# A change to a kernel

A Trainium2 kernel in raw Bass for eight cores. Each change is traced through the code before it is run; then its result is given, and at the end why.

## The inputs

From the reference program:

~~~python
kernel_name = 'mk_conv_seq_d4_conv_nchw512_r2_236206'
~~~

The reference program's inputs, by name, type and shape, before any split over the cores:

~~~text
x: float32 [8, 256, 32, 32]
L0_conv_gn_w: float32 [256]
L0_conv_gn_b: float32 [256]
L0_conv_wq: float32 [256, 256]
L0_conv_bq: float32 [256]
L0_conv_wk: float32 [256, 256]
L0_conv_bk: float32 [256]
L0_conv_wv: float32 [256, 256]
L0_conv_bv: float32 [256]
L0_conv_wp: float32 [256, 256]
L0_conv_bp: float32 [256]
L1_conv_gn_gamma: float32 [256]
L1_conv_gn_beta: float32 [256]
L1_conv_wq: float32 [256, 256]
L1_conv_bq: float32 [256]
L1_conv_wk: float32 [256, 256]
L1_conv_bk: float32 [256]
L1_conv_wv: float32 [256, 256]
L1_conv_bv: float32 [256]
L1_conv_wp: float32 [256, 256]
L1_conv_bp: float32 [256]
L2_conv_Wq: float32 [32, 256]
L2_conv_bq: float32 [32]
L2_conv_Wk: float32 [32, 256]
L2_conv_bk: float32 [32]
L2_conv_Wv: float32 [256, 256]
L2_conv_bv: float32 [256]
L2_conv_gamma: float32 [1]
L3_conv_w_proj: float32 [256, 768]
L3_conv_b_proj: float32 [768]
L3_conv_w_out: float32 [256, 256]
L3_conv_b_out: float32 [256]
~~~

## The kernel

This version passes the check below. Parts that the changes do not touch are left out, as marked.

~~~python
from contextlib import ExitStack
import concourse.bass as bass
from concourse import mybir
F32 = mybir.dt.float32
F32R = mybir.dt.float32r
ALU = mybir.AluOpType
ACT = mybir.ActivationFunctionType
AX_X = mybir.AxisListType.X
CORES = 8
P = 128
C = 256
CT = C // P
N = 1024
NT = N // P
CH = 512
NCH = N // CH
TCH = CH // P
GROUPS = 32
GN_EPS = 1e-6
D = 32
H = 8
HG = P // D
NG = H // HG
ST = 3 * D
SCALE_C = float(C) ** -0.5
SCALE_D = float(D) ** -0.5
DMA = 16
VW = C + 2
BLK = NG * NCH
STEPS3 = BLK * NT
RING3 = 3
PB3 = 5
PAIRS = HG * TCH
SINGLES = NCH * PAIRS
STEP_MAX = SINGLES // NT
LEAD = 4
MAX_FIRST = 4
PV_BANK, DEN_BANK, MAX_BANK = 3, 4, 5
MAX_BANKS = 3
SUM_AT = 4
DIVIDE_AT = 3
DIVIDE_PARTS = 4
ROWS_AT = 4
PROJ_AT = 7
STACKS = [("q", 0, (0,)), ("k", 0, (0,)), ("k", 0, (1,)), ("q", 0, (1,)), ("k", 1, (0, 1)), ("q", 1, (0, 1))]
POOL_STACK = 3
POOL_HEADS = 2
LAG = (2, 2, 3)
EARLY2 = {5: ((0, range(0, 3)),), 6: ((0, range(3, 6)),), 7: ((0, range(6, 8)), (1, range(0, 8)))}
SMALL = {}
for _l in range(2):
    for _name in ("gn_w", "gn_b", "bq", "bk", "bv", "bp"):
        SMALL[_l, _name] = (len(SMALL) * CT, CT)
_at = len(SMALL) * CT
for _key, _width in (((2, "bv"), CT), ((2, "gamma"), 1), ((2, "bq"), 1), ((2, "bk"), 1), ((3, "b"), 3 * NG), ((3, "b_out"), CT)):
    SMALL[_key] = (_at, _width)
    _at += _width
NS = _at
def build(nc, x, consts, small_dram, w_gn, w2, w3, out):
    ctx = ExitStack()
    with ctx:
        def sb(name, shape, dt=F32):
            return ctx.enter_context(nc.sbuf_tensor(name, shape, dt))
        def sem(name):
            return ctx.enter_context(nc.semaphore(name))
        def sems(name, n):
            return [sem(f"{name}{i}") for i in range(n)]
        banks = ctx.enter_context(nc.psum_tensor("banks", [P, 8, CH], F32))
# ... lines 69 to 73 left out
        PB = 3
# ... lines 75 to 99 left out
        def col(l, name):
            at, width = SMALL[l, name]
            return small[:, at:at + width]
# ... lines 103 to 116 left out
        probs3 = [h.rearrange("p t n -> p (t n)"), probs[:, 0:2, :].rearrange("p b n -> p (b n)"), raw23[:, 0:HG * CH],
                  sb("probs3a", [P, HG * CH]), sb("probs3b", [P, HG * CH])]
        probs3 = [b.rearrange("p (h n) -> p h n", h=HG) for b in probs3]
# ... lines 120 to 132 left out
        u_bias_done, o_bias_made, o_bias_done = (sems(n, 2) for n in ("u_bias_done", "o_bias_made", "o_bias_done"))
        out_b_made, out_b_done = sem("out_b_made"), sem("out_b_done")
        gamma_done, ob2_done = sem("gamma_done"), sem("ob2_done")
        w2_hi, w2_lo, w3_hi, w3_lo = sem("w2_hi"), sem("w2_lo"), sem("w3_hi"), sem("w3_lo")
        chain = sem("chain")
        stats_made = sem("stats_made")
        mv_made, gmean_made, gvar_in, gvar_made, ve_made, rstd_made, norm_made = (
            sems(n, 2) for n in ("mv_made", "gmean_made", "gvar_in", "gvar_made", "ve_made", "rstd_made", "norm_made"))
        h_made = sems("h_made", 2)
        hi_done, lo_done = sems("hi_done", 4), sems("lo_done", 4)
        u_made, u_hi_done, u_lo_done = sems("u_made", 3), sems("u_hi_done", 3), sems("u_lo_done", 3)
        v_made, v_hi_done, v_lo_done, t_made = sems("v_made", 3), sems("v_hi_done", 3), sems("v_lo_done", 3), sems("t_made", 2)
        s_made, bias_set, exp_done, rden_done, p_done = (sems(n, 3) for n in ("s_made", "bias_set", "exp_done", "rden_done", "p_done"))
        turn_made, turned_hi, turned_lo = sems("turn_made", 3), sems("turned_hi", 3), sems("turned_lo", 3)
        acc_made, x_new = sems("acc_made", 3), sems("x_new", 3)
        unit_made, unit_hi, unit_full, unit_lo = sem("unit_made"), sem("unit_hi"), sem("unit_full"), sem("unit_lo")
        stacked, pool_stacked, ones_placed = sems("stacked", len(STACKS)), sem("pool_stacked"), sem("ones_placed")
        first_made, first_done = sem("first_made"), sem("first_done")
        max3_made, max3_done, head_max_made, rows_made, rows_done = (sem(n) for n in ("max3_made", "max3_done", "head_max_made", "rows_made", "rows_done"))
        rows_placed = sems("rows_placed", BLK)
        ring3_full, ring3_free, pv3_made, pv3_copied = sem("ring3_full"), sem("ring3_free"), sem("pv3_made"), sem("pv3_copied")
        sum3_done, sum3_used, den3_made = sem("sum3_done"), sem("sum3_used"), sem("den3_made")
        inverted, heads_div, proj_made, out_done, stored = (sem(n) for n in ("inverted", "heads_div", "proj_made", "out_done", "stored"))
        def tile(t):
            return slice(t * P, (t + 1) * P)
        def chunk(ch):
            return slice(ch * CH, (ch + 1) * CH)
        def pair(first):
            return banks[:, first:first + 2, :].rearrange("p a n -> p (a n)")
        def value_banks(j2):
            return 4 + 2 * (j2 % 2)
        def turned_half(part, it, half):
            return turned[:, it // TCH, part, half * TCH:(half + 1) * TCH, tile(it % TCH)]
        def turn_bank(half):
            return banks[:, 4 + half, :].rearrange("p (j n) -> p j n", n=P)
        def halves_turned(it, half):
            return NCH * it + half + 1
        VW_BANK = 4
        BIAS_BANK, BIAS = 6, 8
        FILLER_BANK, FILLERS = 3, (26, 3)
        O_BIAS_BANK = 7
        UNITS = [("q", 0, 0), ("k", 0, 0), ("v", 0, 0), ("v", 0, 1), ("k", 0, 1), ("q", 0, 1),
                 ("q", 1, 0), ("k", 1, 0), ("v", 0, 2), ("v", 0, 3), ("k", 1, 1), ("q", 1, 1)]
        UNIT_BANKS = (0, 1, 6, 7)
        BESIDE = 2
        LATE = 1
        FIRST_BANK = 2
        START3 = [("unit", 2), ("unit", 3), ("unit", 4), ("unit", 5), ("first", 0), ("unit", 6), ("first", 1), ("unit", 7), ("first", 2),
                  ("unit", 8), ("first", 3), ("unit", 9), ("unit", 10)]
        def unit_bank(n):
            return banks[:, UNIT_BANKS[n % len(UNIT_BANKS)], :]
        def qk_before(n):
            return sum(kind != "v" for kind, _, _ in UNITS[:n])
        def unit_whole(k):
            return probs3[PB3 - 1][:, k % HG, :]
        def stack_of(kind, g, ch):
            n = [k == kind and of == g and ch in chunks for k, of, chunks in STACKS].index(True)
            return stacked[n], 3 * DMA * (HG - POOL_HEADS if n == POOL_STACK else HG)
        def unit_index(kind, g, ch):
            return UNITS.index((kind, g, ch))
        RING = []
# ... lines 194 to 197 left out
        def ring(*use):
            n = RING.index(use)
            return n, banks[:, RING_BANK[n], :]
        def ring_before(use):
            return max((n + 1 for n in range(use) if RING_BANK[n] == RING_BANK[use]), default=0)
        def maxima_before(s):
            return min(MAX_FIRST + (STEP_MAX + 2) * s, STEP_MAX * (s + LEAD), (BLK - 1) * SINGLES)
        def maxima_by(s):
            return range(maxima_before(s), maxima_before(s + 1))
        WIDE_FROM = min(s for s in range(STEPS3) if maxima_before(s) == (BLK - 1) * SINGLES) + 1
        four_from = RING.index(("score", WIDE_FROM, 0))
        RING_BANK = [n % RING3 if n < four_from else (MAX_BANK, 0, 1, 2)[(n - four_from) % 4] for n in range(len(RING))]
        def max_bank(c):
            return banks[:, MAX_BANK + c % MAX_BANKS, :]
        def row_bank(n):
            return (ring("rows", n, 0)[1] if n else banks[:, PV_BANK, :])[0:PAIRS, 0:P]
        def proj_bank(t):
            return banks[:, MAX_BANK + 1 + t, :]
        def rows_turned(n):
            return (ring3_full, ring("rows", n, 0)[0] + 1) if n else (rows_made, 1)
        def rows_copied(n):
            return (ring3_free, ring("rows", n, 0)[0] + 1) if n else (rows_done, 1)
        def sum_pairs(s):
            return range((s - SUM_AT) // 2, (s - SUM_AT) // 2 + 1) if s >= SUM_AT and s % 2 == 0 else range(0)
        def stack(eng, n, of_group, done):
            kind, g, chunks = STACKS[n]
            part = "qk".index(kind)
            lo_row, at = (2, 1)[part], slice(chunks[0] * CH, (chunks[-1] + 1) * CH)
            eng.wait_ge(unit_lo, qk_before(unit_index(kind, g, chunks[-1]) + 1))
            for hd in of_group:
                for r in range(3):
                    src = qk3[g][part][r == lo_row][D * hd:D * (hd + 1), at]
                    dst = stacks[g][part][D * r:D * (r + 1), chunks[0]:chunks[-1] + 1, hd, :]
                    src = src.rearrange("p (c n) -> p c n", n=CH)
                    eng.dma_start(dst.bitcast(F32), src.bitcast(F32)).then_inc(done, DMA)
        block = ctx.enter_context(nc.Block())
        @block.sync
        def _(sp):
            for t in range(CT):
                sp.dma_start(xa[:, t, :], x[:, t, :]).then_inc(x_loaded[t], DMA)
            sp.dma_start(raw[:, 0, 0:2], w_gn[0][:, 0:2]).then_inc(wqk_loaded[0], DMA)
            sp.dma_start(raw[:, 0, 2:4], w_gn[0][:, 2:4]).then_inc(wvp_loaded[0], DMA)
# ... lines 240 to 246 left out
            def place_rows(n):
                sp.wait_ge(*rows_copied(n))
                dst = stacks[n // NCH][0][ST:ST + 1, n % NCH, :, :].rearrange("p h (t q) -> p (h t) q", q=P)
                sp.dma_start(dst.bitcast(F32), max_rows[n % 2].bitcast(F32)).then_inc(rows_placed[n], DMA)
# ... lines 251 to 264 left out
        def _(pe):
            mm = nc.tensor.matmul
            def mm3(dst, lhs, rhs, first, last):
                for n, (i, j) in enumerate(((0, 0), (0, 1), (1, 0))):
                    ins = mm(dst, lhs[i], rhs[j], start=first and n == 0, stop=last and n == 2)
                return ins
            def halves(both, *at):
                return [b[at] for b in both]
            full = slice(0, P)
            h_both, u_both, v_both = (h_hi, h_lo), (u_hi, u_lo), (v_hi, v_lo)
            def make_u_weights(l):
                pe.wait_ge(wqk_loaded[l], DMA)
                if l:
                    pe.wait_ge(exp_done[l - 1], NT)
                for t in range(CT):
                    for m in range(CT):
                        ins = mm(banks[:, 0, t * C:(t + 1) * C], raw[:, l, 0, m, tile(t)], raw[:, l, 1, m, :], start=m == 0, stop=m == CT - 1)
                ins.then_inc(uw_made[l], 1)
            def make_v_weights(l, t):
                if t == 0:
                    pe.wait_ge(wvp_loaded[l], DMA)
                for m in range(CT):
                    mm(banks[:, VW_BANK + t, 0:C], raw[:, l, 2, m, tile(t)], raw[:, l, 3, m, :], start=m == 0, stop=m == CT - 1)
            def make_v_weights_bias(l, t):
                for m in range(CT):
                    ins = mm(banks[:, VW_BANK + t, C:VW], raw[:, l, 0, m, tile(t)], col(l, "bk")[:, m:m + 1].to_broadcast([P, VW - C]), start=m == 0, stop=m == CT - 1)
                ins.then_inc(vw_made[l], 1)
            def make_u_bias(l):
                pe.wait_ge(bq_wide_set, l + 1)
                for t in range(CT):
                    for m in range(CT):
                        mm(banks[:, BIAS_BANK, BIAS + t:BIAS + t + 1], raw[:, l, 1, m, tile(t)], col(l, "bq")[:, m:m + 1], start=m == 0, stop=m == CT - 1)
                for m in range(CT):
                    ins = mm(banks[:, BIAS_BANK, BIAS + CT:BIAS + CT + 1], bq_wide[:, l, m, :], col(l, "bk")[:, m:m + 1], start=m == 0, stop=m == CT - 1)
                ins.then_inc(u_bias_made[l], 1)
            def make_o_bias(l):
                pe.wait_ge(v_lo_done[l], 4)
                for t in range(CT):
                    for m in range(CT):
                        ins = mm(banks[:, O_BIAS_BANK, t:t + 1], raw[:, l, 3, m, tile(t)], col(l, "bv")[:, m:m + 1], start=m == 0, stop=m == CT - 1)
                ins.then_inc(o_bias_made[l], 1)
            def make_out_bias():
                pe.wait_ge(out_w_loaded, DMA)
                pe.wait_ge(v_lo_done[2], 1)
                for t in range(CT):
                    for g in range(NG):
                        ins = mm(banks[:, VW_BANK, t:t + 1], out_w[:, g, tile(t)], col(3, "b")[:, 2 * NG + g:2 * NG + g + 1], start=g == 0, stop=g == NG - 1)
                ins.then_inc(out_b_made, 1)
            def group_mean(l):
                pe.wait_ge(mv_made[l], CT)
                mm(banks[:, 6, 0:CT], gmean, mv[:, :, 0], start=True, stop=True).then_inc(gmean_made[l], 1)
            def group_variance(l):
                pe.wait_ge(gvar_in[l], 1)
                mm(banks[:, 7, 0:CT], gmean, vv[:, :], start=True, stop=True).then_inc(gvar_made[l], 1)
# ... lines 319 to 371 left out
            def turn(l, it):
                pe.wait_ge(p_done[l], it + 1)
                for half in range(NCH):
                    if it == 0:
                        pe.wait_ge(v_lo_done[l], 3)
                    else:
                        pe.wait_ge(turned_lo[l], halves_turned(it - 1, half))
                    for j in range(TCH):
                        ins = nc.tensor.transpose(turn_bank(half)[:, j, :], probs[:, it % PB, tile(half * TCH + j)], ident)
                    ins.then_inc(turn_made[l], 1)
# ... lines 382 to 443 left out
            def keep_busy(count):
                for _ in range(count):
                    mm(banks[:, FILLER_BANK, :], filler[:, 0:P], filler, start=True, stop=True)
# ... lines 447 to 466 left out
            def convolve3(n):
                kind, g, at = UNITS[n]
                dst = unit_bank(n)
                pe.wait_ge(lo_done[3], CT * ((at if kind != "v" else at // 2) + 1))
                if n == 0:
                    pe.wait_ge(w3_lo, 3)
# ... lines 473 to 486 left out
                ins.then_inc(unit_made, 1)
            def first_maxima(half, t):
                pe.wait_ge(unit_hi, 1 + unit_index("k", 0, half))
                if half or t:
                    pe.wait_ge(first_done, NCH * (half * TCH + t))
                for hd in range(HG):
                    rows = slice(D * hd, D * (hd + 1))
                    ins = mm(banks[:, FIRST_BANK + hd, :], qk3[0][0][0][rows, tile(t)], qk3[0][1][0][rows, chunk(half)], start=True, stop=True)
                    if hd % 2:
                        ins.then_inc(first_made, 1)
            def row_max3(c):
                n, m = 1 + c // SINGLES, c % SINGLES
                hd, t, half = m // (NCH * TCH), m // NCH % TCH, m % NCH
                g, ch = n // NCH, n % NCH
                if m == 0:
                    pe.wait_ge(*stack_of("q", g, ch))
                    pe.wait_ge(pool_stacked, 3 * POOL_HEADS * DMA)
                    for key_chunk in range(NCH):
                        pe.wait_ge(*stack_of("k", g, key_chunk))
                if c == 0:
                    pe.wait_ge(first_done, 2 * NCH * TCH)
                    pe.wait_ge(unit_hi, len(UNITS))
                    pe.wait_ge(unit_full, qk_before(len(UNITS)))
                if c >= MAX_BANKS:
                    pe.wait_ge(max3_done, c - MAX_BANKS + 1)
                mm(max_bank(c), stacks[g][0][0:ST, ch, hd, tile(t)], stacks[g][1][0:ST, half, hd, :], start=True, stop=True).then_inc(max3_made, 1)
            def turn_max3(n):
                pe.wait_ge(head_max_made, n + 1)
                if n:
                    pe.wait_ge(ring3_free, ring_before(ring("rows", n, 0)[0]))
                mm(row_bank(n), head_max[:, n, :], ident, start=True, stop=True).then_inc(rows_turned(n)[0], 1)
            def score3(s, hd):
                n = s // NT
                g, ch, jt = n // NCH, n % NCH, s % NT
                if jt == 0 and hd == 0:
                    if n == 0:
                        pe.wait_ge(unit_full, qk_before(len(UNITS)))
                        pe.wait_ge(unit_hi, len(UNITS))
                        pe.wait_ge(first_done, 2 * NCH * TCH)
                        pe.wait_ge(*stack_of("q", 0, 0))
# ... lines 527 to 532 left out
                if before:
                    pe.wait_ge(ring3_free, before)
                if use == four_from:
                    pe.wait_ge(max3_done, (BLK - 1) * SINGLES)
                mm(dst, stacks[g][1][0:ST + 1, jt // TCH, hd, tile(jt % TCH)], stacks[g][0][0:ST + 1, ch, hd, :], start=True, stop=True).then_inc(ring3_full, 1)
            def weigh3(s):
                n, jt = s // NT, s % NT
                pe.wait_ge(ring3_free, ring("score", s, HG - 1)[0] + 1)
                if s == 0:
                    pe.wait_ge(rows_done, 1)
                if jt == 0 and n:
                    pe.wait_ge(pv3_copied, n)
                for hd in range(HG):
                    ins = mm(banks[D * hd:D * (hd + 1), PV_BANK, :], v3[:, jt, (n // NCH * HG + hd) * D:(n // NCH * HG + hd + 1) * D],
                             probs3[s % PB3][:, hd, :], start=jt == 0, stop=jt == NT - 1)
                ins.then_inc(pv3_made, 1)
            def add_denominators(s, first, last):
                for hd in range(HG):
                    ins = mm(banks[D * hd:D * (hd + 1), DEN_BANK, :], ones[:, :], probs3[s % PB3][:, hd, :], start=first, stop=last)
                return ins
            def denominators(k):
                n, at = k // (NT // 2), k % (NT // 2)
                pe.wait_ge(sum3_done, k + 1)
                if at == 0 and n:
                    pe.wait_ge(inverted, (DIVIDE_PARTS - 1) * (n - 1) + 1)
                ins = add_denominators(2 * k, at == 0, at == NT // 2 - 1)
                ins.then_inc(sum3_used, 1)
            def project(ch, t, groups):
                pe.wait_ge(heads_div, groups[-1] * NCH + ch + 1)
                if ch:
                    pe.wait_ge(out_done, t + 1)
                elif t == 0:
                    pe.wait_ge(max3_done, (BLK - 1) * SINGLES)
                for group in groups:
                    ins = mm(proj_bank(t), out_w[:, group, tile(t)], heads[:, group, chunk(ch)], start=group == 0, stop=group == NG - 1)
                if groups[-1] == NG - 1:
                    ins.then_inc(proj_made, 1)
            weigh(2, 1, 0, range(NT // 2))
            for n in range(BESIDE):
                convolve3(n)
            weigh(2, 1, 0, range(NT // 2, NT))
            first_maxima(0, 0)
            weigh(2, 1, 1, range(3))
            first_maxima(0, 1)
# ... lines 577 to 583 left out
                else:
                    first_maxima(1, n)
            turn_max3(0)
            for n in range(len(UNITS) - LATE, len(UNITS)):
                convolve3(n)
            for c in range(maxima_before(0)):
                row_max3(c)
            for s in range(STEPS3):
                n, jt = s // NT, s % NT
                maxima = list(maxima_by(s))
                for hd in range(HG):
                    score3(s, hd)
                    for c in maxima[hd:hd + 1]:
                        row_max3(c)
                for c in maxima[HG:]:
                    row_max3(c)
                if s:
                    weigh3(s - 1)
                for k in sum_pairs(s):
                    denominators(k)
                if jt == ROWS_AT and n + 1 < BLK:
                    turn_max3(n + 1)
                if n == BLK - 1 and jt == PROJ_AT:
                    for t in range(CT):
                        project(0, t, range(NG))
            for t in range(CT):
                project(1, t, range(1))
            denominators(STEPS3 // 2 - 2)
            add_denominators(STEPS3 - 2, False, False)
            pe.wait_ge(ring3_free, ring("score", STEPS3 - 1, HG - 1)[0] + 1)
            add_denominators(STEPS3 - 1, False, True).then_inc(den3_made, 1)
            weigh3(STEPS3 - 1)
            for t in range(CT):
                project(1, t, range(1, NG))
        @block.scalar
        def _(act):
            run = nc.scalar.activation
            act.dma_start(small[:, :], small_dram).then_inc(small_loaded, DMA)
            act.dma_start(ident_mean[:, :, :], consts).then_inc(consts_loaded, DMA)
            def split_u_weights(l):
                act.wait_ge(uw_made[l], 1)
                run(u_w[0].rearrange("p t c -> p (t c)"), banks[:, 0, :], ACT.Copy).then_inc(uw_hi_done[l], 1)
            def split_v_weights(l):
                act.wait_ge(vw_made[l], CT)
                run(v_w[0][:, :, :], banks[:, VW_BANK:VW_BANK + CT, 0:VW], ACT.Copy).then_inc(vw_hi_done[l], 1)
            def normalise(l, ch):
                act.wait_ge(norm_made[l], 1)
                for t in range(CT):
                    run(h_hi[:, t, chunk(ch)], xa[:, t, chunk(ch)], ACT.Identity, bias=gn_t[:, t:t + 1], scale=gn_s[:, t:t + 1]).then_inc(hi_done[l], 1)
            def split_input(l, ch, tiles=range(CT)):
                for t in tiles:
                    act.wait_ge(x_new[l - 1], CT * ch + t + 1)
                    run(h_hi[:, t, chunk(ch)], xa[:, t, chunk(ch)], ACT.Copy).then_inc(hi_done[l], 1)
            def split_u(l, k):
                which, ch = k % 2, k // 2
                act.wait_ge(u_made[l], k + 1)
                if l < 2:
                    if k == 0:
                        act.wait_ge(u_bias_done[l], 1)
                    run(u_hi[:, which, chunk(ch)], banks[:, k, :], ACT.Identity, bias=u_b[:, l, which:which + 1]).then_inc(u_hi_done[l], 1)
                else:
                    run((q2, k2)[which][:, chunk(ch)], banks[0:ST, k, :], ACT.Identity, bias=col(2, ("bq", "bk")[which])[0:ST, :]).then_inc(u_hi_done[l], 1)
            def split_values(l, j2):
                act.wait_ge(v_made[l], j2 + 1)
                first = value_banks(j2)
                run(v_hi[:, 2 * j2:2 * j2 + 2, :], banks[:, first:first + 2, 0:C], ACT.Copy).then_inc(v_hi_done[l], 1)
            def exps(l, it):
                act.wait_ge(bias_set[l], it + 1)
                if it >= PB:
                    act.wait_ge(turn_made[l], halves_turned(it - PB, NCH - 1))
                run(probs[:, it % PB, :], pair(2 * (it % 2)), ACT.Exp, bias=bias[:, it:it + 1], scale=SCALE_C if l < 2 else 1.0,
                    accum_out=den[:, it:it + 1]).then_inc(exp_done[l], 1)
            def split_turned(l, it):
                for half in range(NCH):
                    act.wait_ge(turn_made[l], halves_turned(it, half))
                    run(turned_half(0, it, half), turn_bank(half), ACT.Copy).then_inc(turned_hi[l], 1)
            def attend(l):
                if l < 2:
# ... lines 662 to 693 left out
            attend(0)
            act.wait_ge(w2_loaded, DMA)
            run(qk_w2[0].rearrange("p a t c -> p (a t c)"), raw_qk2, ACT.Copy).then_inc(w2_hi, 1)
            act.wait_ge(gamma_done, 1)
            run(v_w2[0].rearrange("p t c -> p (t c)"), gamma_wv, ACT.Copy).then_inc(w2_hi, 1)
            split_u_weights(1)
# ... lines 700 to 702 left out
            split_input(2, 0)
            act.wait_ge(w3_loaded, DMA)
            for part in range(3):
                run(w_qkv3[0][:, part], raw3[:, part], ACT.Copy).then_inc(w3_hi, 1)
# ... lines 707 to 709 left out
            def unit_high(n):
                kind, g, at = UNITS[n]
                act.wait_ge(unit_made, n + 1)
                if kind == "v":
                    run(v3[:, 2 * at:2 * at + 2, :].rearrange("p t c -> p (t c)"), unit_bank(n), ACT.Copy).then_inc(unit_hi, 1)
                else:
                    part = "qk".index(kind)
                    run(qk3[g][part][0][:, chunk(at)], unit_bank(n), ACT.Identity, bias=col(3, "b")[:, part * NG + g:part * NG + g + 1]).then_inc(unit_hi, 1)
            def unit_entire(n):
                kind, g, at = UNITS[n]
                if kind == "v":
                    return
                part, k = "qk".index(kind), qk_before(n)
                if k >= HG:
                    act.wait_ge(unit_lo, k - HG + 1)
                run(unit_whole(k), unit_bank(n), ACT.Identity, bias=col(3, "b")[:, part * NG + g:part * NG + g + 1]).then_inc(unit_full, 1)
            def copy_rows(n):
                act.wait_ge(*rows_turned(n))
                if n >= 2:
                    act.wait_ge(rows_placed[n - 2], DMA)
                run(max_rows[n % 2], row_bank(n), ACT.Copy, scale=-1.0).then_inc(rows_copied(n)[0], 1)
            def exp3(s):
                if s == PB3 - 1:
                    act.wait_ge(unit_lo, qk_before(len(UNITS)))
                if s >= PB3:
                    before = s - PB3
                    act.wait_ge(pv3_made, before + 1)
                    if before % 2:
                        act.wait_ge(sum3_done, before // 2 + 1)
                    else:
                        act.wait_ge(sum3_used, before // 2 + 1)
                for hd in range(HG):
                    use, src = ring("score", s, hd)
                    act.wait_ge(ring3_full, use + 1)
                    run(probs3[s % PB3][:, hd, :], src, ACT.Exp, scale=SCALE_D).then_inc(ring3_free, 1)
            def copy_heads(n):
                act.wait_ge(pv3_made, (n + 1) * NT)
                if n:
                    act.wait_ge(heads_div, n)
                run(heads_raw, banks[:, PV_BANK, :], ACT.Copy).then_inc(pv3_copied, 1)
            for n in range(BESIDE):
                unit_high(n)
            for n in range(BESIDE):
                unit_entire(n)
            split_input(3, 1)
            for n in range(BESIDE, len(UNITS) - LATE):
                unit_high(n)
                unit_entire(n)
            copy_rows(0)
            for n in range(len(UNITS) - LATE, len(UNITS)):
                unit_high(n)
                unit_entire(n)
# ... lines 762 to 769 left out
        def _(pool):
            tt = nc.gpsimd.tensor_tensor
            pool.wait_ge(set_for_pool, 1)
            pool.wait_ge(small_loaded, DMA)
            for l in range(2):
                tt(bq_wide[:, l, :, :], ones[:, 0:1].unsqueeze(2).to_broadcast([P, CT, P]), col(l, "bq").unsqueeze(2).to_broadcast([P, CT, P]),
                   ALU.mult).then_inc(bq_wide_set, 1)
            def attend(l):
                for it in range(NT):
                    pool.wait_ge(exp_done[l], it + 1)
                    tt(rden[:, it:it + 1], den[:, it:it + 1], neg_one[:, :], ALU.pow).then_inc(rden_done[l], 1)
                    pool.wait_ge(rden_done[l], it + 1)
                    tt(probs[:, it % PB, :], probs[:, it % PB, :], rden[:, it:it + 1].to_broadcast([P, N]), ALU.mult).then_inc(p_done[l], 1)
            for l in range(3):
                if l < 2:
                    pool.wait_ge(ve_made[l], 1)
                    tt(rstd[:, :], ve[:, :], neg_half[:, :], ALU.pow).then_inc(rstd_made[l], 1)
                if l == 0:
                    pool.wait_ge(w2_loaded, DMA)
                    tt(gamma_wv, raw_v2, col(2, "gamma").to_broadcast([P, CT * C]), ALU.mult).then_inc(gamma_done, 1)
                attend(l)
            def place_ones(g):
                pool.wait_ge(acc_made[2], CT * (g + 1))
                nc.gpsimd.memset(stacks[g][1][ST:ST + 1, :, :].bitcast(F32), 1.0).then_inc(ones_placed, 1)
                pool.wait_ge(ones_placed, g + 1)
            def unit_low(n):
                kind, g, at = UNITS[n]
                if kind == "v":
                    return
                hi, lo = qk3[g]["qk".index(kind)]
                pool.wait_ge(unit_full, qk_before(n) + 1)
                tt(lo[:, chunk(at)], unit_whole(qk_before(n)), hi[:, chunk(at)].bitcast(F32), ALU.subtract).then_inc(unit_lo, 1)
            place_ones(0)
            for n in range(BESIDE):
                unit_low(n)
            pool.wait_ge(hi_done[3], CT + 1)
            tt(h_lo[:, 0, chunk(1)], xa[:, 0, chunk(1)], h_hi[:, 0, chunk(1)].bitcast(F32), ALU.subtract).then_inc(lo_done[3], 1)
            for n in range(BESIDE, len(UNITS)):
                unit_low(n)
                if UNITS[n] == ("q", 0, 1):
                    stack(pool, POOL_STACK, range(POOL_HEADS), pool_stacked)
            pool.wait_ge(unit_lo, qk_before(len(UNITS)))
            for g in range(1, NG):
                place_ones(g)
            def sum_pair(k):
                pool.wait_ge(ring3_free, ring("score", 2 * k + 1, HG - 1)[0] + 1)
                pool.wait_ge(pv3_made, 2 * k + 1)
                both, other = (probs3[s % PB3].rearrange("p h n -> p (h n)") for s in (2 * k, 2 * k + 1))
                tt(both, both, other, ALU.add).then_inc(sum3_done, 1)
            def divide_heads(n):
                pool.wait_ge(inverted, (DIVIDE_PARTS - 1) * (n + 1))
                pool.wait_ge(pv3_copied, n + 1)
                tt(heads[:, n // NCH, chunk(n % NCH)], heads_raw, rden3[:, :], ALU.mult).then_inc(heads_div, 1)
            for k in range(STEPS3 // 2 - 1):
                sum_pair(k)
                if k % (NT // 2) == 1 and k > 1:
                    divide_heads(k // (NT // 2) - 1)
        @block.vector
        def _(dve):
            tt, ts, stt = nc.vector.tensor_tensor, nc.vector.tensor_scalar, nc.vector.scalar_tensor_tensor
            links = [0]
            def link(ins):
                links[0] += 1
                ins.then_inc(chain, 1)
                dve.wait_ge(chain, links[0])
# ... lines 835 to 839 left out
            def statistics(ch, tiles=range(CT)):
                for t in tiles:
                    nc.vector.bn_stats(stats[:, t, ch, :], xa[:, t, chunk(ch)]).then_inc(stats_made, 1)
            def normalise(l):
# ... lines 844 to 846 left out
                dve.wait_ge(gmean_made[l], 1)
                tt(dm[:, :], mv[:, :, 0], banks[:, 6, 0:CT], ALU.subtract).then_inc(chain, 1)
                nc.vector.tensor_copy(gm[:, :], banks[:, 6, 0:CT])
                links[0] += 1
                dve.wait_ge(chain, links[0])
                link(tt(dm[:, :], dm[:, :], dm[:, :], ALU.mult))
                tt(vv[:, :], dm[:, :], mv[:, :, 1], ALU.add).then_inc(gvar_in[l], 1)
                dve.wait_ge(gvar_made[l], 1)
                ts(ve[:, :], banks[:, 7, 0:CT], GN_EPS, None, ALU.add).then_inc(ve_made[l], 1)
                if l:
                    split_u_weights(l)
# ... lines 858 to 864 left out
            def split_normalised(l, ch):
                for t in range(CT):
                    ts(h[:, t, chunk(ch)], xa[:, t, chunk(ch)], gn_s[:, t:t + 1], gn_t[:, t:t + 1], ALU.mult, ALU.add).then_inc(h_made[l], 1)
                if l == 0 and ch == 0:
                    split_u_weights(0)
                for t in range(CT):
                    part = ch * CT + t + 1
                    dve.wait_ge(h_made[l], part)
                    dve.wait_ge(hi_done[l], part)
                    tt(h_lo[:, t, chunk(ch)], h[:, t, chunk(ch)], h_hi[:, t, chunk(ch)].bitcast(F32), ALU.subtract).then_inc(lo_done[l], 1)
            def split_input(l, ch, tiles=range(CT)):
                for t in tiles:
                    dve.wait_ge(hi_done[l], ch * CT + t + 1)
                    tt(h_lo[:, t, chunk(ch)], xa[:, t, chunk(ch)], h_hi[:, t, chunk(ch)].bitcast(F32), ALU.subtract).then_inc(lo_done[l], 1)
            def split_u_weights(l):
                dve.wait_ge(uw_hi_done[l], 1)
                tt(u_w[1].rearrange("p t c -> p (t c)"), banks[:, 0, :], u_w[0].rearrange("p t c -> p (t c)").bitcast(F32), ALU.subtract).then_inc(uw_lo_done[l], 1)
            def split_v_weights(l):
                dve.wait_ge(vw_hi_done[l], 1)
                tt(v_w[1][:, :, :], banks[:, VW_BANK:VW_BANK + CT, 0:VW], v_w[0][:, :, :].bitcast(F32), ALU.subtract).then_inc(vw_lo_done[l], 1)
            def keep_u_bias(l):
                dve.wait_ge(u_bias_made[l], 1)
                nc.vector.tensor_copy(u_b[:, l, :], banks[:, BIAS_BANK, BIAS:BIAS + CT])
                nc.vector.tensor_copy(t_b[:, l:l + 1], banks[:, BIAS_BANK, BIAS + CT:BIAS + CT + 1]).then_inc(u_bias_done[l], 1)
            def keep_o_bias(l):
                dve.wait_ge(o_bias_made[l], 1)
                tt(o_b[:, l, :], banks[:, O_BIAS_BANK, 0:CT], col(l, "bp"), ALU.add).then_inc(o_bias_done[l], 1)
            def keep_out_bias():
                dve.wait_ge(out_b_made, 1)
                tt(out_b[:, :], banks[:, VW_BANK, 0:CT], col(3, "b_out"), ALU.add).then_inc(out_b_done, 1)
            def split_u(l, k):
                which, ch = k % 2, k // 2
                dve.wait_ge(u_hi_done[l], k + 1)
                if l < 2:
                    stt(out=u_lo[:, which, chunk(ch)], in0=banks[:, k, :], scalar=u_b[:, l, which:which + 1],
                        in1=u_hi[:, which, chunk(ch)].bitcast(F32), op0=ALU.add, op1=ALU.subtract).then_inc(u_lo_done[l], 1)
                else:
                    rows = (slice(2 * D, 3 * D), slice(D, 2 * D))[which]
                    low = u_hi[rows, which, chunk(ch)]
                    stt(out=low, in0=banks[rows, k, :], scalar=col(2, ("bq", "bk")[which])[rows, :], in1=low.bitcast(F32),
                        op0=ALU.add, op1=ALU.subtract).then_inc(u_lo_done[l], 1)
            def split_values(l, j2):
                first = value_banks(j2)
                dve.wait_ge(v_hi_done[l], j2 + 1)
                if l < 2:
                    ts(t_row[:, 2 * j2:2 * j2 + 2].unsqueeze(2), banks[:, first:first + 2, C:C + 1], t_b[:, l:l + 1], None, ALU.add).then_inc(t_made[l], 1)
                tt(v_lo[:, 2 * j2:2 * j2 + 2, :], banks[:, first:first + 2, 0:C], v_hi[:, 2 * j2:2 * j2 + 2, :].bitcast(F32), ALU.subtract).then_inc(v_lo_done[l], 1)
            def row_maximum(l, it):
                at = slice(it, it + 1)
                dve.wait_ge(s_made[l], it + 1)
                if l == 2:
                    nc.vector.tensor_reduce(bias[:, at], pair(2 * (it % 2)), AX_X, ALU.max, negate=True).then_inc(bias_set[l], 1)
                else:
                    link(nc.vector.tensor_reduce(row_max[:, at], pair(2 * (it % 2)), AX_X, ALU.max))
                    dve.wait_ge(t_made[l], it // 2 + 1)
                    link(tt(full_max[:, at], row_max[:, at], t_row[:, at], ALU.add))
                    stt(out=bias[:, at], in0=full_max[:, at], scalar=t_row[:, at], in1=neg_scale[:, :], op0=ALU.subtract, op1=ALU.mult).then_inc(bias_set[l], 1)
            def split_turned(l, it):
                for half in range(NCH):
                    dve.wait_ge(turned_hi[l], halves_turned(it, half))
                    tt(turned_half(1, it, half), turn_bank(half), turned_half(0, it, half).bitcast(F32), ALU.subtract).then_inc(turned_lo[l], 1)
            def finish(l, ch, mt):
                dve.wait_ge(acc_made[l], ch * CT + mt + 1)
                stt(out=xa[:, mt, chunk(ch)], in0=banks[:, 6 + mt, :], scalar=o_b[:, l, mt:mt + 1], in1=xa[:, mt, chunk(ch)],
                    op0=ALU.add, op1=ALU.add).then_inc(x_new[l], 1)
            def attend(l):
                if l < 2:
# ... lines 932 to 981 left out
            dve.wait_ge(w2_hi, 1)
            tt(qk_w2[1].rearrange("p a t c -> p (a t c)"), raw_qk2, qk_w2[0].rearrange("p a t c -> p (a t c)").bitcast(F32), ALU.subtract).then_inc(w2_lo, 1)
            dve.wait_ge(w2_hi, 2)
            tt(v_w2[1].rearrange("p t c -> p (t c)"), gamma_wv, v_w2[0].rearrange("p t c -> p (t c)").bitcast(F32), ALU.subtract).then_inc(w2_lo, 1)
            for t in range(CT):
                finish(0, 1, t)
# ... lines 988 to 995 left out
            for part in range(3):
                dve.wait_ge(w3_hi, part + 1)
                tt(w_qkv3[1][:, part], raw3[:, part], w_qkv3[0][:, part].bitcast(F32), ALU.subtract).then_inc(w3_lo, 1)
            finish(1, 1, 0)
            finish(1, 1, 1)
# ... lines 1001 to 1003 left out
            split_input(3, 0)
            def row_max3(c):
                n, m = 1 + c // SINGLES, c % SINGLES
                dve.wait_ge(max3_made, c + 1)
                nc.vector.tensor_reduce(half_max[:, n % 2, m // NCH, m % NCH:m % NCH + 1], max_bank(c), AX_X, ALU.max).then_inc(max3_done, 1)
                if m == SINGLES - 1:
                    dve.wait_ge(max3_done, c + 1)
                    join_halves(n)
            def join_halves(n):
                nc.vector.tensor_reduce(head_max[:, n, :], half_max[:, n % 2, :, :], AX_X, ALU.max).then_inc(head_max_made, 1)
            def first_maxima(half, t):
                of_heads = half_max[:, 0, :, half].rearrange("p (h t) -> p h t", h=HG)
                for at in range(0, HG, 2):
                    dve.wait_ge(first_made, NCH * (half * TCH + t) + at // 2 + 1)
                    nc.vector.tensor_reduce(of_heads[:, at:at + 2, t], banks[:, FIRST_BANK + at:FIRST_BANK + at + 2, :], AX_X, ALU.max).then_inc(first_done, 1)
            def invert_denominators(n, part):
                if part == 0:
                    if n < BLK - 1:
                        dve.wait_ge(sum3_used, (n + 1) * (NT // 2))
                    else:
                        dve.wait_ge(den3_made, 1)
                    if n:
                        dve.wait_ge(heads_div, n)
                    nc.vector.transpose(rden3[:, :], banks[:, DEN_BANK, :]).then_inc(inverted, 1)
                else:
                    dve.wait_ge(inverted, (DIVIDE_PARTS - 1) * n + part)
                    if part == 1:
                        nc.vector.reciprocal(rden_turned[:, :], rden3[:, :].rearrange("p (b d) -> p b d", d=D)[:, :, 0]).then_inc(inverted, 1)
                    else:
                        nc.vector.transpose(rden3[:, :], rden_turned[:, :].unsqueeze(2).to_broadcast([P, CH // D, D])).then_inc(inverted, 1)
            def divide_last():
                n = BLK - 1
                dve.wait_ge(inverted, (DIVIDE_PARTS - 1) * BLK)
                dve.wait_ge(pv3_made, STEPS3)
                tt(heads[:, n // NCH, chunk(n % NCH)], banks[:, PV_BANK, :], rden3[:, :], ALU.mult).then_inc(heads_div, 1)
            def add_projection(ch, t):
                dve.wait_ge(proj_made, ch * CT + t + 1)
                stt(out=xa[:, t, chunk(ch)], in0=proj_bank(t), scalar=out_b[:, t:t + 1], in1=xa[:, t, chunk(ch)],
                    op0=ALU.add, op1=ALU.add).then_inc(out_done, 1)
            first_maxima(0, 0)
            finish(2, 1, 0)
            first_maxima(0, 1)
            first_maxima(0, 2)
            finish(2, 1, 1)
            dve.wait_ge(lo_done[3], CT + 1)
            split_input(3, 1, [1])
            first_maxima(0, 3)
            for t in range(TCH):
                first_maxima(1, t)
            dve.wait_ge(first_done, 2 * NCH * TCH)
            join_halves(0)
            for c in range(maxima_before(0)):
                row_max3(c)
            for s in range(STEPS3):
                n, jt = s // NT, s % NT
                maxima = list(maxima_by(s))
                for c in maxima[0:2]:
                    row_max3(c)
                if n and 0 <= jt - DIVIDE_AT < DIVIDE_PARTS - 1:
                    invert_denominators(n - 1, jt - DIVIDE_AT)
                for c in maxima[2:]:
                    row_max3(c)
            for t in range(CT):
                add_projection(0, t)
            for part in range(DIVIDE_PARTS - 1):
                invert_denominators(BLK - 1, part)
            divide_last()
            for t in range(CT):
                add_projection(1, t)
def kernel(**inputs):
    import numpy as np
    import concourse.bacc as bacc
    from concourse.bass_utils import run_bass_kernel_spmd
    inputs = {name: np.asarray(a) for name, a in inputs.items()}
    nc = bacc.Bacc("TRN2", target_bir_lowering=False, num_devices=1, dynamic_dma_scratch_size=1024)
    def tiles(w):
        return w.reshape(-1, P, w.shape[-1]).transpose(1, 0, 2)
    def columns(v):
        return v.reshape(-1, P).T
# ... lines 1083 to 1093 left out
    small += [np.tile(inputs[f"L2_conv_{name}"], P // D).reshape(P, 1) for name in ("bq", "bk")]
# ... lines 1095 to 1098 left out
    stacked = [tiles(np.tile(inputs[f"L2_conv_{name}"].T, (1, 3))).reshape(P, CT * ST) for name in ("Wq", "Wk")]
# ... lines 1100 to 1103 left out
    aps = {name: nc.dram_tensor(f"in_{name}", a.shape, F32, kind="ExternalInput").ap() for name, a in arrays.items()}
    x = nc.dram_tensor("in_x", (P, CT, N), F32, kind="ExternalInput").ap()
    out = nc.dram_tensor("out", (P, CT, N), F32, kind="ExternalOutput").ap()
# ... lines 1107 to 1112 left out
~~~

## The check

Each version is built for the chip and then run in the instruction-level simulator with its race detector on. The run must end, and the outputs must be finite and agree with the reference within bounds. A version can fail by a data race, a semaphore race, a deadlock, NaN or inf, wrong values, a read of memory that it has not written, or a refusal by the build. The simulator fills memory that was never written with NaN and refuses most reads of bytes that still belong to an earlier tile.

## Change 1, to the kernel above

~~~diff
--- before.py
+++ after.py
@@ -38,6 +38,9 @@
 PV_BANK, DEN_BANK, MAX_BANK = 3, 4, 5
 MAX_BANKS = 3
 SUM_AT = 4
+QUADS = range(1, 7)
+QUAD_AT = 6
+ALONE_FROM = 5
 DIVIDE_AT = 3
 DIVIDE_PARTS = 4
 ROWS_AT = 4
@@ -151,7 +154,7 @@
         max3_made, max3_done, head_max_made, rows_made, rows_done = (sem(n) for n in ("max3_made", "max3_done", "head_max_made", "rows_made", "rows_done"))
         rows_placed = sems("rows_placed", BLK)
         ring3_full, ring3_free, pv3_made, pv3_copied = sem("ring3_full"), sem("ring3_free"), sem("pv3_made"), sem("pv3_copied")
-        sum3_done, sum3_used, den3_made = sem("sum3_done"), sem("sum3_used"), sem("den3_made")
+        sum3_done, sum3_carried, sum3_used, den3_made = sem("sum3_done"), sem("sum3_carried"), sem("sum3_used"), sem("den3_made")
         inverted, heads_div, proj_made, out_done, stored = (sem(n) for n in ("inverted", "heads_div", "proj_made", "out_done", "stored"))
         def tile(t):
             return slice(t * P, (t + 1) * P)
@@ -217,8 +220,26 @@
             return (ring3_full, ring("rows", n, 0)[0] + 1) if n else (rows_made, 1)
         def rows_copied(n):
             return (ring3_free, ring("rows", n, 0)[0] + 1) if n else (rows_done, 1)
-        def sum_pairs(s):
-            return range((s - SUM_AT) // 2, (s - SUM_AT) // 2 + 1) if s >= SUM_AT and s % 2 == 0 else range(0)
+        SUMS = []
+        for _k in range(STEPS3 // 2 - 1):
+            if _k // 2 not in QUADS:
+                SUMS.append((2 * _k + SUM_AT, _k))
+            elif _k % 2:
+                SUMS.append((4 * (_k // 2) + QUAD_AT, _k))
+        def sums_at(s):
+            return [g for g, (at, _) in enumerate(SUMS) if at == s]
+        def sums_through(n):
+            return sum(k < (n + 1) * NT // 2 for _, k in SUMS)
+        def sum_used(s):
+            return [k for _, k in SUMS].index(s // 2) + 1
+        def carried(k):
+            return k % 2 == 1 and k // 2 in QUADS
+        def pool_heads(k):
+            return HG // 2 if carried(k) and k // 2 < ALONE_FROM else 0
+        def adds_done(k):
+            return sum(1 + (pool_heads(i) > 0) for i in range(k + 1))
+        def quads_through(q):
+            return sum(i <= q for i in QUADS)
         def stack(eng, n, of_group, done):
             kind, g, chunks = STACKS[n]
             part = "qk".index(kind)
@@ -550,12 +571,14 @@
                 for hd in range(HG):
                     ins = mm(banks[D * hd:D * (hd + 1), DEN_BANK, :], ones[:, :], probs3[s % PB3][:, hd, :], start=first, stop=last)
                 return ins
-            def denominators(k):
-                n, at = k // (NT // 2), k % (NT // 2)
-                pe.wait_ge(sum3_done, k + 1)
-                if at == 0 and n:
+            def denominators(g):
+                k = SUMS[g][1]
+                n = k // (NT // 2)
+                first, last = g == 0 or SUMS[g - 1][1] // (NT // 2) < n, n < BLK - 1 and g + 1 == sums_through(n)
+                pe.wait_ge(sum3_done, adds_done(k))
+                if first and n:
                     pe.wait_ge(inverted, (DIVIDE_PARTS - 1) * (n - 1) + 1)
-                ins = add_denominators(2 * k, at == 0, at == NT // 2 - 1)
+                ins = add_denominators(2 * k, first, last)
                 ins.then_inc(sum3_used, 1)
             def project(ch, t, groups):
                 pe.wait_ge(heads_div, groups[-1] * NCH + ch + 1)
@@ -599,8 +622,8 @@
                     row_max3(c)
                 if s:
                     weigh3(s - 1)
-                for k in sum_pairs(s):
-                    denominators(k)
+                for g in sums_at(s):
+                    denominators(g)
                 if jt == ROWS_AT and n + 1 < BLK:
                     turn_max3(n + 1)
                 if n == BLK - 1 and jt == PROJ_AT:
@@ -608,7 +631,7 @@
                         project(0, t, range(NG))
             for t in range(CT):
                 project(1, t, range(1))
-            denominators(STEPS3 // 2 - 2)
+            denominators(len(SUMS) - 1)
             add_denominators(STEPS3 - 2, False, False)
             pe.wait_ge(ring3_free, ring("score", STEPS3 - 1, HG - 1)[0] + 1)
             add_denominators(STEPS3 - 1, False, True).then_inc(den3_made, 1)
@@ -735,9 +758,13 @@
                     before = s - PB3
                     act.wait_ge(pv3_made, before + 1)
                     if before % 2:
-                        act.wait_ge(sum3_done, before // 2 + 1)
+                        act.wait_ge(sum3_done, adds_done(before // 2))
+                    elif carried(before // 2 + 1):
+                        act.wait_ge(sum3_carried, quads_through(before // 4))
+                        if pool_heads(before // 2 + 1):
+                            act.wait_ge(sum3_done, adds_done(before // 2) + 1)
                     else:
-                        act.wait_ge(sum3_used, before // 2 + 1)
+                        act.wait_ge(sum3_used, sum_used(before))
                 for hd in range(HG):
                     use, src = ring("score", s, hd)
                     act.wait_ge(ring3_full, use + 1)
@@ -812,8 +839,16 @@
             for g in range(1, NG):
                 place_ones(g)
             def sum_pair(k):
+                pool.wait_ge(pv3_made, 2 * k + 1)
+                if pool_heads(k):
+                    pool.wait_ge(sum3_done, adds_done(k - 1))
+                    of_pool = slice(HG - pool_heads(k), HG)
+                    half, pair_sum = (probs3[s % PB3][:, of_pool, :].rearrange("p h n -> p (h n)") for s in (2 * k, 2 * k - 2))
+                    tt(half, half, pair_sum, ALU.add).then_inc(sum3_done, 1)
+                    pool.wait_ge(sum3_done, adds_done(k) - 1)
+                if carried(k):
+                    pool.wait_ge(sum3_carried, quads_through(k // 2))
                 pool.wait_ge(ring3_free, ring("score", 2 * k + 1, HG - 1)[0] + 1)
-                pool.wait_ge(pv3_made, 2 * k + 1)
                 both, other = (probs3[s % PB3].rearrange("p h n -> p (h n)") for s in (2 * k, 2 * k + 1))
                 tt(both, both, other, ALU.add).then_inc(sum3_done, 1)
             def divide_heads(n):
@@ -1019,7 +1054,7 @@
             def invert_denominators(n, part):
                 if part == 0:
                     if n < BLK - 1:
-                        dve.wait_ge(sum3_used, (n + 1) * (NT // 2))
+                        dve.wait_ge(sum3_used, sums_through(n))
                     else:
                         dve.wait_ge(den3_made, 1)
                     if n:
@@ -1040,6 +1075,13 @@
                 dve.wait_ge(proj_made, ch * CT + t + 1)
                 stt(out=xa[:, t, chunk(ch)], in0=proj_bank(t), scalar=out_b[:, t:t + 1], in1=xa[:, t, chunk(ch)],
                     op0=ALU.add, op1=ALU.add).then_inc(out_done, 1)
+            def carry_pair(q):
+                k = 2 * q + 1
+                dve.wait_ge(sum3_done, adds_done(k - 1))
+                dve.wait_ge(pv3_made, 2 * k + 1)
+                of_dve = slice(0, HG - pool_heads(k))
+                half, pair_sum = (probs3[s % PB3][:, of_dve, :].rearrange("p h n -> p (h n)") for s in (2 * k, 2 * k - 2))
+                tt(half, half, pair_sum, ALU.add).then_inc(sum3_carried, 1)
             first_maxima(0, 0)
             finish(2, 1, 0)
             first_maxima(0, 1)
@@ -1057,6 +1099,8 @@
             for s in range(STEPS3):
                 n, jt = s // NT, s % NT
                 maxima = list(maxima_by(s))
+                if s % 4 == 0 and s // 4 - 1 in QUADS:
+                    carry_pair(s // 4 - 1)
                 for c in maxima[0:2]:
                     row_max3(c)
                 if n and 0 <= jt - DIVIDE_AT < DIVIDE_PARTS - 1:
~~~

### Trace

1. Hunks in order.
 - Constants: `QUADS` = 1..6, `QUAD_AT` = 6, `ALONE_FROM` = 5.
 - One new semaphore, `sum3_carried`.
 - `sum_pairs` is replaced by the `SUMS` list and helpers (`adds_done`, `sum_used`, `quads_through`, `pool_heads`).
 - PE: `denominators` takes an index into `SUMS`, with new first/last flags, waits `adds_done(k)`, writes bank 4; its two callers follow.
 - ACT: `exp3` gets new reuse waits on `probs3`.
 - Pool: `sum_pair` adds a half-width add and a wait on `sum3_carried`, and the `pv3_made` wait moves up.
 - DVE: `invert_denominators` waits `sums_through(n)`; new `carry_pair` runs at s = 8, 12, 16, 20, 24, 28.

2. Constants: HG=4, NT=8, BLK=4, STEPS3=32, PB3=5, STEP_MAX=4, SINGLES=32. `SUMS` = (4,0),(6,1),(10,3),(14,5),(18,7),(22,9),(26,11),(30,13),(32,14): nine entries. `sums_through` gives 3, 5, 7, 9. The entry at 32 is outside the loop and is issued by `denominators(len(SUMS) - 1)`, so every entry runs exactly once.

3. Does every step enter its denominator once? Block 0: pairs 0 and 1 directly, pair 3 carrying pair 2. Block 1: 5 carries 4, 7 carries 6. Block 2: 9 carries 8, 11 carries 10. Block 3: 13 carries 12, then 14, then steps 30 and 31 directly. A quad never crosses a block (steps 4q..4q+3). The flags: first at g=0,3,5,7; last at g=2,4,6; block 3 closes with `add_denominators(STEPS3 - 1, False, True)`. Values are complete.

4. Count of `sum3_done`, incremented by Pool alone. `pool_heads` is 2 for k=3,5,7,9 and 0 otherwise. `adds_done` for k=0..14 is 1,2,3,5,6,8,9,11,12,14,15,16,17,18,19. In `sum_pair(3)`: wait 3, half add makes 4, `adds_done(k) - 1` = 4 is waited, the full add makes 5. This matches. The half add reads a pair sum that Pool itself wrote; the skill's GPSIMD page says consecutive Pool instructions are no barrier, and `pool.wait_ge(sum3_done, adds_done(k - 1))` supplies the semaphore. The full add after the half add has its own wait too.

5. Does `carry_pair` touch bytes in use? q=1, k=3: it writes slot 6%5=1, heads 0–1, and reads slot 4. `sum3_done` ≥ 3 means pair 2 is summed. `pv3_made` ≥ 7 means `weigh3(6)`, the last PE read of the raw step 6, is over; that weigh waited for all four exps of step 6. Pool's half touches heads 2–3 of the same slot, so the bytes are disjoint. The full-width Pool add waits `sum3_carried` ≥ 1 before overwriting and reading DVE's half. For k=11 and 13 `of_dve` is all four heads and Pool issues no half, so nothing is missed or doubled.

6. Can `exp3` overwrite a slot too soon? s=9: before=4, slot 4 holds pair 2's sum. `carried(3)` is true: `sum3_carried` ≥ 1 covers the DVE read, `sum3_done` ≥ adds_done(2)+1 = 4 covers the Pool half. s=10: before=5, `sum3_done` ≥ 3 covers the `other` read. s=11: before=6, `sum_used` = 3, the PE denominator matmul that reads the quad. s=12: before=7, `sum3_done` ≥ 5. s=25: before=20, carried ≥ 5 and no Pool half exists. s=29: carried ≥ 6. s=31: before=26, k=13, `sum3_used` ≥ 8. `sum_used` is only asked for k=0,1,3,5,..,13, all in the list. s=5: before=0, `carried(1)` is false since 0 is not in `QUADS`, and `sum3_used` ≥ 1 is met at PE step 4.

7. Is there a cycle? First quad: `carry_pair(1)` opens DVE step 8, after every maximum of step 7. It needs `weigh3(6)` (PE step 7, whose row maxima DVE has already served) and pair 2, which needs no carry. `exp3(9)` needs that carry, and PE can stall at `score3(9)`; nothing the carry needs lies later. PE step 10 waits `sum3_done` ≥ 5, which needs score 7, the half and the carry. DVE step 11 inverts after `sum3_used` ≥ 3, met at PE step 10.

8. Middle trip: `carry_pair(2)` at DVE step 12 waits 6 and `pv3_made` 11 (PE step 11). Pool then runs half 5, full 5, and only then `divide_heads(0)`, which needs `inverted` 3 from DVE step 13. `exp3(13)` needs half 5, ahead of that divide, so PE step 13 feeds DVE its maxima. PE step 14 needs `inverted` ≥ 1, given at DVE step 11. `turn_max3(2)` at PE step 12 needs maxima below 64, finished by DVE step 11 (`maxima_before(12)` = 64). That closes this trip.

9. Later trips: `carry_pair(4)` at 20 needs 12 and `pv3_made` 19; the 96 maxima end at DVE step 19, ahead of it. Inversion 1 at step 19 needs 5, met at PE step 18. Inversion 2 at step 27 needs 7 (PE step 26) and `heads_div` 2, from Pool after pair 9. `carry_pair(6)` at 28 needs 17 and `pv3_made` 27. PE step 30 needs 18 and `inverted` ≥ 7. PE step 31's `project` needs `heads_div` 3, which Pool issues after pair 13 and before pair 14. Pair 14 gives 19 for the post-loop denominator. The ACT main loop is left out, so the place of `copy_heads` is not seen; its printed waits (`pv3_made`, `heads_div`) are all satisfiable by the order above.

10. Bank 4: could PE start a new block while DVE transposes it? Inversion n waits for the last denominator of block n, and the next first matmul waits `inverted` ≥ 3(n-1)+1 for its n. The pair excludes overlap, as the skill's PSUM page requires by bank.

11. Semaphore races: `sum3_carried` rises on DVE alone, one per quad, each before the Pool add that enables the next; `sum3_used` rises on PE alone in `SUMS` order. No wait can be met by a foreign increment.

12. Legality: `probs3[..][:, 0:2, :].rearrange("p h n -> p (h n)")` is a contiguous [128, 1024] view; operands are SBUF, both inputs start at partition 0, so the skill's VectorE quadrant hazard does not arise. No SBUF is added, and only one semaphore. `score3` is partly left out, and the diff does not alter it.

13. Weighing: counts, flags, slot reuse and queue order all close. The riskiest new access is the DVE carry reading a pair sum that `exp3` will overwrite; `act.wait_ge(sum3_carried, quads_through(before // 4))` closes it, with the `sum3_done` wait beside it for Pool's half. The forecast is a pass, with the remaining doubt in the omitted ACT loop.

Verdict before the run: it passes the check (chance of passing: 90 in 100).

### Result

The version passed the check.

## Why change 1 passed

A near version failed with a data race:

~~~text
RaceCondition: Single-core race (core 0)
READ(probs3b) without proper synchronization with prior op WRITE(probs3b) which is Pool instruction #78, but this READ is only synchronized with Pool instructions through #77.
Prior Instruction I-3044 :  PL TensorTensor wait:S[ring3_free]>=25 out=[dt.float32@probs3b_set:[[2048, 128], [1, 2048]]] in=[dt.float32@probs3b_set:[[2048, 128], [1, 2048]], dt.float32@h_set:[[2048, 128], [1, 2048]]] op=AluOpType.add  update:S[sum3_done]++1
[cut]
~~~

From that version to this one:

~~~diff
--- before.py
+++ after.py
@@ -842,4 +842,5 @@
                 pool.wait_ge(pv3_made, 2 * k + 1)
                 if pool_heads(k):
+                    pool.wait_ge(sum3_done, adds_done(k - 1))
                     of_pool = slice(HG - pool_heads(k), HG)
                     half, pair_sum = (probs3[s % PB3][:, of_pool, :].rearrange("p h n -> p (h n)") for s in (2 * k, 2 * k - 2))
~~~

The likeliest place to break was Pool's new half add for a carried pair. In `sum_pair(k)` it reads `probs3[(2 * k - 2) % PB3]`, the sum that `sum_pair(k - 1)` left there. At k=3 that is slot 4, `probs3b`. The line that orders it is `pool.wait_ge(sum3_done, adds_done(k - 1))`, here `sum3_done` ≥ 3, which only the add of pair 2 completes.

The near version differs by that line alone. Its message gives as prior op a Pool add with `probs3b` as output and inputs `probs3b` and `h`, 2048 wide. Slots 4 and 0 fit k=2, 7 and 12; the wait `ring3_free` ≥ 25 (24 exps through step 5 and one row copy) makes it `sum_pair(2)`. The printed part of the message does not name the reader. The one line that removes the race holds Pool right before its half add, which at k=3 reads slot 4, while DVE's `carry_pair` already waits `sum3_done` ≥ 3; so the reader is that half add.

The deciding rule, from the message and the one-line diff, is that for the detector program order on Pool does not order a read after Pool's own write. The GPSIMD page says consecutive Pool instructions are no barrier between cores, but the stale read it describes is of partitions that a different core wrote, while both adds here cover the same 128 partitions. In the kernel before the change, the printed Pool adds never read a pair sum back: PE read it behind `pe.wait_ge(sum3_done, k + 1)`. Behaviour on a chip: not run.

The trace in hindsight. The forecast was right. Step 4 decided it: it asked whether Pool's half add reads Pool's own sum and closed it with `pool.wait_ge(sum3_done, adds_done(k - 1))`, the very line the near version lacks. The recounts agree: `adds_done` runs 1,2,3,5,6,8,9,11,12,14,15,16,17,18,19, `SUMS` has nine entries, and `sums_through` gives 3, 5, 7, 9. Step 13 ranked DVE's carry against `exp3` as riskiest, while the near version broke at step 4's access. Steps 9 and 12 named left-out lines, the ACT main loop and `score3`. The pass settles in the simulator that the unseen place of `copy_heads` makes no deadlock.

To carry over. When a change makes a Pool instruction read what the preceding Pool instruction wrote, check for a wait on that producer's own semaphore count before the read, and recount that count if the change adds increments.
